# A change to a kernel

A Trainium2 kernel in raw Bass. Each change is traced through the code before it is run; then its result is given, and at the end why.

## The inputs

The reference program's inputs, by name, type and shape:

~~~text
x: float32 [4, 256, 64, 64]
L0_conv_Wq: float32 [32, 256]
L0_conv_Wk: float32 [32, 256]
L0_conv_Wv: float32 [256, 256]
L0_conv_Wo: float32 [256, 256]
L0_conv_gamma: float32 [1]
L1_conv_mag_w: float32 [256, 256]
L1_conv_mag_b: float32 [256]
L1_conv_phase_w: float32 [512, 512]
L1_conv_phase_b: float32 [512]
L1_conv_mag_gamma: float32 [256]
L1_conv_mag_beta: float32 [256]
L1_conv_mag_mean: float32 [256]
L1_conv_mag_var: float32 [256]
L1_conv_phase_gamma: float32 [512]
L1_conv_phase_beta: float32 [512]
L1_conv_phase_mean: float32 [512]
L1_conv_phase_var: float32 [512]
L1_conv_alpha: float32 [1]
~~~

## The kernel

This version passes the check below. Parts that the changes do not touch are left out, as marked.

~~~python
import concourse.bass as bass
from concourse import mybir
from contextlib import ExitStack
B, C, HW = 4, 256, 64 * 64
DQK = 32
CT = C // 128
CH = 512
NCH = HW // CH
MT = HW // 128
SUB = CH // 128
ALL = B * NCH
ROWS, WID = CH // 64, 64
LOWN = CH // 4
SCALE = DQK ** -0.5
EPS = 1e-5
SHIFT = 9.0
EVEN_FIRST = NCH // 2 + 1
UW = C + 1
LEAD = 2
ROUND_X, ROUND_CONV, SCAN, NEGATIVE = 9, 14, 12, 26
DOUBLE = (8, 10, 13, 15, 17, 24, 27)
MAXIMA = [(j, m) for j in range(SUB) for m in range(NCH)]
class Plan:
    def __init__(self, steps, before=None):
        self.numbered, self.number = {}, {}
        for t, tasks in sorted(steps.items()):
            self.numbered[t] = [(len(self.number) + i, task) for i, task in enumerate(tasks)]
            self.number.update({task: n for n, task in self.numbered[t]})
        self.uses = len(self.number) // 2
        assert len(self.number) % 2 == 0
        kind, turns = before or (None, 0)
        self.first = kind.first + turns if kind else 0
        self.start = kind.start + kind.uses * turns if kind else 0
def steps_with_maxima(steps):
    left = list(MAXIMA)
    for t in range(4, 29):
        for _ in range(2 if t in DOUBLE else 1):
            steps.setdefault(t, []).append(("max",) + left.pop(0))
    assert not left
    steps[29] = [("negmax",)]
    return steps
FULL = Plan(steps_with_maxima({0: [("kq",), ("u", 0)], 2: [("u", 1)], 5: [("y", 0)], 6: [("y", 1)], 19: [("low", 0)],
                               20: [("low", 1)], 21: [("high", 0)], 23: [("high", 1)]}))
LAST = Plan(steps_with_maxima({4: [("y", 0)], 5: [("y", 1)], 19: [("low", 0, 1)], 21: [("high", 0)], 23: [("high", 1)]}),
            before=(FULL, ALL - NCH))
FINAL = Plan({4: [("y", 0)], 5: [("y", 1)], 19: [("low", 0)], 20: [("low", 1)], 21: [("high", 0)], 23: [("high", 1)]},
             before=(LAST, NCH - 1))
TAIL = Plan({0: [("y", 0), ("y", 1), ("low", 0), ("low", 1), ("high", 0), ("high", 1)]}, before=(FINAL, 1))
MAXIMA_BY_KEYS = [(j, m) for m in range(NCH) for j in range(SUB)]
FIRST = [("wu", 0), ("wu", 1)] + [("max",) + jm for jm in MAXIMA_BY_KEYS] + [("negmax",)]
def attention_conv(nc, x, wqk, wv, wo, phase_w, mag_w, params, gamma, alpha, out, q_dram):
    f32, f32r, f16 = mybir.dt.float32, mybir.dt.float32r, mybir.dt.float16
    ALU, ACT, AX = mybir.AluOpType, mybir.ActivationFunctionType, mybir.AxisListType
# ... lines 54 to 57 left out
    with ctx:
        def sb(name, shape, dt=f32):
            return ctx.enter_context(nc.sbuf_tensor(name, shape, dt))
        def sem(name):
            return ctx.enter_context(nc.semaphore(name))
# ... lines 63 to 66 left out
        wkq = [sb(f"wkq{i}", [128, CT, 4 * DQK], f32r) for i in range(2)]
        wu = [sb(f"wu{i}", [128, CT, C], f32r) for i in range(2)]
        wp = [sb(f"wp{i}", [128, 2 * CT, C], f32r) for i in range(2)]
        wm = [sb(f"wm{i}", [128, CT, C], f32r) for i in range(2)]
        ident = sb("ident", [128, 128])
        par = sb("par", [128, 5, 2, CT])
        var = sb("var", [128, 2, CT])
        half = sb("half", [128, 2, CT])
        spare = sb("spare", [128, 4])
        quarter = sb("quarter", [128, 1])
        rstd = sb("rstd", [128, 2, CT])
        bnA = sb("bnA", [128, 2, CT])
        bnB = sb("bnB", [128, 2, CT])
        al1 = sb("al1", [128, 1])
# ... lines 81 to 89 left out
        xb, xr, xs = sb("xb", [128, CT, CH]), sb("xr", [128, CT, CH]), sb("xs", [128, CT, CH])
        xbh, xbl = sb("xbh", [128, CT, CH], f32r), sb("xbl", [128, CT, CH], f32r)
# ... lines 92 to 112 left out
        wraw_p = high[:, :, :, :].rearrange("p t r w -> p (t r w)").rearrange("p (t n) -> p t n", n=C)
        wraw_m = p32[:, 0, :].rearrange("p (t n) -> p t n", n=C)
        wraw_v = p32[:, 1, :].rearrange("p (t n) -> p t n", n=C)
        wraw_o = on[:, 0:CT, :]
        wraw_qk = on[:, CT:2 * CT, 0:2 * DQK]
        x0 = [buf.bitcast(f32)[:, 0:HW].rearrange("p (i t n) -> p i t n", t=CT, n=CH)
              for buf in (ul[1][:, :, :].rearrange("p m n -> p (m n)"), uh_flat[1][:, :])]
        odd_hi, odd_lo = [buf[:, :, 1:ROWS + 1, :].rearrange("p t r w -> p t (r w)") for buf in (hh, hl)]
        O = [ctx.enter_context(nc.psum_tensor(f"O{i}", [128, 512], f32)) for i in range(SUB)]
        S = [ctx.enter_context(nc.psum_tensor(f"S{i}", [128, 512], f32)) for i in range(2)]
        M = [ctx.enter_context(nc.psum_tensor(f"M{i}", [128, 512], f32)) for i in range(2)]
        PK = [[O[0], O[1], O[2]], [O[3], S[0], S[1]]]
        w_loaded, par_loaded = sem("w_loaded"), sem("par_loaded")
        x0_loaded = [sem(f"x0_loaded{c}") for c in range(NCH)]
        scan_loaded, scanned = [sem("scan_even_loaded"), sem("scan_odd_loaded")], sem("scanned")
        xb_loaded, xr_loaded, xs_loaded = sem("xb_loaded"), sem("xr_loaded"), sem("xs_loaded")
        x_hi, x_split = [sem("even_hi"), sem("odd_hi")], [sem("even_split"), sem("odd_split")]
        qsave_ready, qsave_free, qraw_loaded, qst_ready = sem("qsave_ready"), sem("qsave_free"), sem("qraw_loaded"), sem("qst_ready")
        consts, pool_step = sem("consts"), sem("pool_step")
        w_hi, w_split, wu_hi = sem("w_hi"), sem("w_split"), sem("wu_hi")
        bound, reduced, sstep, scaled, dstep = sem("bound"), sem("reduced"), sem("sstep"), sem("scaled"), sem("dstep")
        var_ready, bn_ready = sem("var_ready"), sem("bn_ready")
        proj_filled, proj_hi, proj_free = sem("proj_filled"), sem("proj_hi"), sem("proj_free")
# ... lines 136 to 147 left out
        low4_ready, rstd_ready, banks_set, pmax_reduced = sem("low4_ready"), sem("rstd_ready"), sem("banks_set"), sem("pmax_reduced")
        FB = (len(FIRST) + 1) // 2, len(FIRST) // 2
        def use(plan, g, n):
            return plan.uses * g + (FB[n % 2] + plan.start - plan.uses * plan.first + n // 2)
        def emptied(eng, plan, g, *tasks):
            for task in tasks:
                n = plan.number[task]
                eng.wait_ge(m_free[n % 2], use(plan, g, n) + 1)
        def kind_of(plan, kind):
            return [task for task in plan.number if task[0] == kind]
# ... lines 158 to 171 left out
        HR = ROWS // 2
        def rows(buf, t, r):
            return buf[:, t, :, :].rearrange("p (h two) (w s) -> p two h w s", two=2, s=2)[:, r]
        def spread(buf, t):
            return buf[:, t, :].rearrange("p (h w a) -> p h w a", h=HR, a=1).to_broadcast([128, HR, WID // 2, 2])
# ... lines 177 to 195 left out
        def low_conv_in(eng, ops, g):
            eng.wait_ge(hh_ready, g + 1)
            for t in range(CT):
                for r in (0, HR):
                    ops.tensor_tensor(hl[:, t, 1 + r:1 + r + HR, :], high[:, t, r:r + HR, :],
                                            hh[:, t, 1 + r:1 + r + HR, :].bitcast(f32), ALU.subtract)
            ops.tensor_tensor(hl[:, :, 0, :], high[:, :, ROWS - 1, :], hh[:, :, 0, :].bitcast(f32), ALU.subtract)
            ops.tensor_tensor(ll[:, :, :], low[:, :, :], lh[:, :, :].bitcast(f32), ALU.subtract).then_inc(conv_in, 1)
        block = ctx.enter_context(nc.Block())
        @block.sync
        def _(sp):
            sp.dma_start(wraw_v, wv.rearrange("(t p) n -> p t n", p=128)).then_inc(w_loaded, 16)
            sp.dma_start(wraw_o, wo.rearrange("(t p) n -> p t n", p=128)).then_inc(w_loaded, 16)
            sp.dma_start(wraw_qk, wqk.rearrange("(t p) n -> p t n", p=128)).then_inc(w_loaded, 16)
            for c in range(2):
                sp.dma_start(x0[c % 2][:, c // 2], x_v[0, c]).then_inc(x0_loaded[c], 16)
            sp.dma_start(wraw_p, phase_w.rearrange("(t p) n -> p t n", p=128)).then_inc(w_loaded, 16)
            sp.dma_start(wraw_m, mag_w.rearrange("(t p) n -> p t n", p=128)).then_inc(w_loaded, 16)
            sp.dma_start(par[:, :, :, :], params).then_inc(par_loaded, 16)
            sp.dma_start(gam[:, :], gamma.partition_broadcast(128)).then_inc(par_loaded, 16)
            sp.dma_start(al1[:, :], alpha.partition_broadcast(128)).then_inc(par_loaded, 16)
            for c in range(2, NCH):
                sp.dma_start(x0[c % 2][:, c // 2], x_v[0, c]).then_inc(x0_loaded[c], 16)
            sp.dma_start(xb[:, :, :], x_v[1, 0]).then_inc(xb_loaded, 16)
            def fetch_q(slot):
                for s in range(3):
                    src = q_dram[slot] if isinstance(slot, int) else q_dram[slot].rearrange("k q n -> (k q) n")
                    sp.dma_start(qraw[s * DQK:(s + 1) * DQK, :], src).then_inc(qraw_loaded, 16)
            for c in range(2):
                sp.dma_start((xr, xs)[c % 2][:, :, :], x_v[1, c]).then_inc(scan_loaded[c % 2], 16)
            for c in range(NCH):
                sp.wait_ge(qsave_ready, c + 1)
# ... lines 228 to 273 left out
        def _(pe):
            def wide(bank, stat, mov, last=None):
                products = [(a, b) for pa, pb in ((0, 0), (0, 1), (1, 0)) for a, b in zip(stat[pa], mov[pb])]
                for i, (a, b) in enumerate(products):
                    ins = nc.tensor.matmul(bank, a, b, start=(i == 0), stop=(i == len(products) - 1))
                return ins
            def project_kq(bank, xs):
                return wide(bank[:, :], [[wkq[v][:, t, :] for t in range(CT)] for v in range(2)],
                            [[xs[v][:, t, :] for t in range(CT)] for v in range(2)])
            def project_u(bank, xs, half_i):
                for m in range(2):
                    px = slice((2 * half_i + m) * 128, (2 * half_i + m + 1) * 128)
                    ins = wide(bank[:, m * C:(m + 1) * C], [[xs[v][:, t, px] for t in range(CT)] for v in range(2)],
                               [[wu[v][:, t, :] for t in range(CT)] for v in range(2)])
                return ins
            def transposed(bank, h):
                for j in range(SUB):
                    ins = nc.tensor.transpose(bank[:, j * 128:(j + 1) * 128], on[:, j, h * 128:(h + 1) * 128], ident[:, :])
                return ins
            def low_conv(bank, *tiles):
                for i, o in enumerate(tiles):
                    ins = wide(bank[:, i * LOWN:(i + 1) * LOWN],
                               [[wm[v][:, t, o * 128:(o + 1) * 128] for t in range(CT)] for v in range(2)],
                               [[(lh, ll)[v][:, t, :] for t in range(CT)] for v in range(2)])
                return ins
            def high_conv(bank, oh):
                return wide(bank[:, :], [[wp[v][:, s * CT + t, oh * 128:(oh + 1) * 128] for s in range(2) for t in range(CT)]
                                         for v in range(2)],
                            [[(hh, hl)[v][:, t, 1 - s:1 - s + ROWS, :].rearrange("p r w -> p (r w)")
                              for s in range(2) for t in range(CT)] for v in range(2)])
            def max_scores(bank, j, keys_at):
                return nc.tensor.matmul(bank[:, :], qst[:, j * 128:(j + 1) * 128], kst[0:96, keys_at],
                                        start=True, stop=True)
            def negmax_rows(bank):
                for j in range(SUB):
                    ins = nc.tensor.transpose(bank[:, j * 128:(j + 1) * 128],
                                              nmax[:, j:j + 1].to_broadcast([128, 128]), ident[:, :])
                return ins
            pe.wait_ge(w_loaded, 5 * 16)
            pe.wait_ge(consts, 1)
            for n in range(2):
                for t in range(CT):
                    ins = nc.tensor.matmul(M[n][:, 0:C], wraw_v[:, t, n * 128:(n + 1) * 128],
                                           wraw_o[:, t, :], start=(t == 0), stop=(t == CT - 1))
                ins.then_inc(m_filled[n], 1)
            nc.tensor.transpose(O[0][:, 0:128], ident[:, :], ident[:, :]).then_inc(pv_done, 1)
            pe.wait_ge(w_split, 1)
            for n in range(CT):
                pe.wait_ge(m_free[n], 1)
            def first_max(m, j):
                n = 2 + j
                pe.wait_ge(m_free[n % 2], SUB // 2 * m + n // 2)
                max_scores(M[n % 2], j, ds(m * CH, CH)).then_inc(m_filled[n % 2], 1)
            def first_projections(i, s, xs, with_maxima):
                m = 2 * i + s - 2
                pe.wait_ge(x_split[s], i + 1)
                pe.wait_ge(proj_free, 6 * i + 3 * s + 1)
                project_kq(PK[s][0], xs).then_inc(proj_filled, 1)
                if with_maxima:
                    first_max(m, 0)
                    first_max(m, 1)
                for hf in range(2):
                    project_u(PK[s][1 + hf], xs, hf).then_inc(proj_filled, 1)
                    if with_maxima:
                        first_max(m, 2 + hf)
            FIRST_X = ((0, (xbh, xbl)), (1, (odd_hi, odd_lo)))
            for s, xs in FIRST_X:
                first_projections(0, s, xs, False)
            pe.wait_ge(qst_ready, 1)
            with pe.Fori(1, NCH // 2) as i:
                for s, xs in FIRST_X:
                    first_projections(i, s, xs, True)
            pe.wait_ge(proj_free, 4 + 3 * NCH)
            for m in (NCH - 2, NCH - 1):
                for j in range(SUB):
                    first_max(m, j)
            n = len(FIRST) - 1
            pe.wait_ge(m_free[n % 2], n // 2)
            pe.wait_ge(nmax_ready, 1)
            negmax_rows(M[n % 2]).then_inc(m_filled[n % 2], 1)
            pe.wait_ge(m_free[0], FB[0])
            def scores(g, parity, t):
                if t >= LEAD:
                    pe.wait_ge(probs_ready, MT * g + t - 1)
                at = parity * HW + t * 128
                nc.tensor.matmul(S[t % 2][:, :], kst[:, at:at + 128], qcur[:, :],
                                 start=True, stop=True).then_inc(s_filled, 1)
            def tasks(g, plan, keys_next, t):
                for n, task in plan.numbered.get(t, []):
                    kind = task[0]
                    bank = M[n % 2]
                    pe.wait_ge(m_free[n % 2], use(plan, g, n))
                    if kind in ("kq", "u"):
                        pe.wait_ge(x_split[0], EVEN_FIRST + g)
                        ins = project_kq(bank, (xbh, xbl)) if kind == "kq" else project_u(bank, (xbh, xbl), task[1])
                    elif kind == "y":
                        pe.wait_ge(on_ready, g + 2)
                        ins = transposed(bank, task[1])
                    elif kind == "low":
# ... lines 373 to 414 left out
            for n, task in TAIL.numbered[0]:
                pe.wait_ge(m_free[n % 2], use(TAIL, ALL, n))
                if task[0] == "y":
                    pe.wait_ge(on_ready, ALL + 2)
                    ins = transposed(M[n % 2], task[1])
                elif task[0] == "low":
                    pe.wait_ge(conv_in, ALL + 1)
                    ins = low_conv(M[n % 2], *task[1:])
                else:
                    ins = high_conv(M[n % 2], task[1])
                ins.then_inc(m_filled[n % 2], 1)
        @block.scalar
        def _(act):
            act.wait_ge(w_loaded, 5 * 16)
            for s in range(4):
                src = slice(DQK, 2 * DQK) if s < 3 else slice(0, DQK)
                nc.scalar.activation(wkq[0][:, :, s * DQK:(s + 1) * DQK], wraw_qk[:, :, src], ACT.Copy)
            nc.scalar.activation(wp[0][:, :, :], wraw_p, ACT.Copy)
            nc.scalar.activation(wm[0][:, :, :], wraw_m, ACT.Copy).then_inc(w_hi, 1)
            for n in range(CT):
                act.wait_ge(m_filled[n], 1)
                nc.scalar.activation(wu[0][:, n, :], M[n][:, 0:C], ACT.Copy).then_inc(wu_hi, 1)
            for s, hi in ((0, xbh[:, :, :]), (1, odd_hi)):
                act.wait_ge(x0_loaded[s], 16)
                nc.scalar.activation(hi, x0[s][:, 0], ACT.Copy).then_inc(x_hi[s], 1)
            act.wait_ge(scaled, 1)
            for c in range(2, NCH):
                act.wait_ge(x0_loaded[c], 16)
            def take_projections(i, s):
                filled = 6 * i + 3 * s
                act.wait_ge(proj_filled, filled + 1)
                nc.scalar.activation(kst[0:96, ds((2 * i + s) * CH, CH)], PK[s][0][0:96, :], ACT.Copy).then_inc(proj_hi, 1)
                act.wait_ge(qsave_free, 16 * (2 * i + s + 1))
                nc.scalar.activation(qsave[96:128, :], PK[s][0][96:128, :], ACT.Copy).then_inc(qsave_ready, 1)
                for hf in range(2):
                    act.wait_ge(proj_filled, filled + 2 + hf)
                    nc.scalar.activation(uh[0][:, ds((2 * i + s) * SUB + 2 * hf, 2), 0:C],
                                         PK[s][1 + hf][:, :].rearrange("p (m n) -> p m n", n=C),
                                         ACT.Copy, scale=uscale[0][:, 0:1]).then_inc(proj_hi, 1)
            FIRST_HI = ((0, xbh[:, :, :]), (1, odd_hi))
            for s, hi in FIRST_HI:
                take_projections(0, s)
                nc.scalar.activation(hi, x0[s][:, 1], ACT.Copy).then_inc(x_hi[s], 1)
            act.wait_ge(qraw_loaded, 16 * 3)
            nc.scalar.activation(qst[:, :], qraw[:, :], ACT.Copy).then_inc(q_hi, 1)
            with act.Fori(1, NCH // 2 - 1) as i:
                for s, hi in FIRST_HI:
                    take_projections(i, s)
                    nc.scalar.activation(hi, x0[s][:, ds(i + 1, 1)].rearrange("p i t n -> p (i t) n"), ACT.Copy).then_inc(x_hi[s], 1)
            take_projections(NCH // 2 - 1, 0)
            act.wait_ge(xb_loaded, 16)
            nc.scalar.activation(xbh[:, :, :], xb[:, :, :], ACT.Copy).then_inc(x_hi[0], 1)
            take_projections(NCH // 2 - 1, 1)
            act.wait_ge(bn_ready, 1)
            act.wait_ge(banks_set, 1)
            def copy_out(g, j):
                if j < SUB - 1:
                    act.wait_ge(o_done, (SUB - 1) * g + j + 1)
                else:
                    act.wait_ge(pv_done, MT * g + 1)
                act.wait_ge(on_ready, g + 1)
                nc.scalar.activation(oraw[:, j, :], O[j][:, 0:UW], ACT.Copy).then_inc(o02_out, 1)
            def probabilities(g, t):
                act.wait_ge(s_filled, MT * g + t + 1)
                if t >= 4:
                    act.wait_ge(pv_done, MT * g + t - 2)
                nc.scalar.activation(ph[:, t % 4, :], S[t % 2][:, :], ACT.Exp, scale=SCALE)
                if t >= 2:
                    act.wait_ge(lo_ready, MT * g + t - 1)
                nc.scalar.activation(p32[:, t % 2, :], S[t % 2][:, :], ACT.Exp, scale=SCALE).then_inc(probs_ready, 1)
            def take(bank, task, g, parity, c):
                kind = task[0]
                if kind == "kq":
                    nc.scalar.activation(kst[0:96, ds(c * CH + (1 - parity) * HW, CH)], bank[0:96, :], ACT.Copy).then_inc(k_hi, 1)
                    act.wait_ge(qsave_free, 16 * (NCH + g + 1))
                    nc.scalar.activation(qsave[96:128, :], bank[96:128, :], ACT.Copy).then_inc(qsave_ready, 1)
                elif kind == "u":
                    nc.scalar.activation(uh[1 - parity][:, ds(c * SUB + 2 * task[1], 2), 0:C],
                                         bank[:, :].rearrange("p (m n) -> p m n", n=C),
                                         ACT.Copy, scale=uscale[1 - parity][:, 0:1]).then_inc(u_hi, 1)
            def norm_low(bank, g, tiles, free):
                act.wait_ge(out_ready, g + 1)
                for i, o in enumerate(tiles):
                    ins = nc.scalar.activation(zlow[:, o, :], bank[:, i * LOWN:(i + 1) * LOWN], ACT.Identity,
                                               scale=bnA[:, 0, o:o + 1], bias=bnB[:, 0, o:o + 1])
                ins.then_inc(free, 1)
            def norm_high(bank, g, o, free):
                act.wait_ge(out_stored, 16 * g + 16)
                nc.scalar.activation(z[:, o, :], bank[:, :], ACT.Identity, scale=bnA[:, 1, o:o + 1],
                                     bias=bnB[:, 1, o:o + 1]).then_inc(free, 1)
            def round_conv(g):
                act.wait_ge(high_ready, g + 2)
                nc.scalar.activation(hh[:, :, 1:ROWS + 1, :], high[:, :, :, :], ACT.Copy)
                nc.scalar.activation(hh[:, :, 0, :], high[:, :, ROWS - 1, :], ACT.Copy)
                nc.scalar.activation(lh[:, :, :], low[:, :, :], ACT.Copy).then_inc(hh_ready, 1)
# ... lines 510 to 538 left out
            def before_image(image, parity):
                act.wait_ge(scaled, image + 2)
# ... lines 541 to 552 left out
        def _(dve):
            chain = [0]
            def done(ins):
                chain[0] += 1
                ins.then_inc(dstep, 1)
                dve.wait_ge(dstep, chain[0])
            nc.vector.memset(half[:, :, :], -0.5).then_inc(on_ready, 1)
            nc.vector.memset(quarter[:, :], 0.25).then_inc(out_stored, 16)
            nc.vector.memset(uh[0][:, :, C:C + 1], 1.0).then_inc(qsave_free, 16)
            nc.vector.memset(ogain[:, :], 1.0).then_inc(xs_scanned, 1)
            nc.vector.memset(spare[:, 3:4], 0.0).then_inc(o_done, SUB - 1)
            dve.wait_ge(consts, 1)
            done(nc.vector.tensor_tensor(prod[:, :], ident[:, 96:97], ident[:, 97:98], ALU.add))
            nc.vector.tensor_scalar(kst[96:128, :], ident[96:128, 0:1].to_broadcast([32, 2 * HW]), 0.0,
                                    prod[96:128, 0:1], ALU.mult, ALU.add)
            done(nc.vector.tensor_scalar(losel[:, :], ident[:, 96:97], 1.0, None, ALU.subtract))
            dve.wait_ge(par_loaded, 3 * 16)
            done(nc.vector.tensor_scalar(var[:, :, :], par[:, 4, :, :], EPS, None, ALU.add))
            nc.vector.tensor_scalar(al1[:, :], al1[:, :], 1.0, None, ALU.subtract).then_inc(var_ready, 1)
            dve.wait_ge(rstd_ready, 1)
            done(nc.vector.tensor_tensor(bnA[:, :, :], par[:, 1, :, :], rstd[:, :, :], ALU.mult))
            done(nc.vector.tensor_tensor(bnB[:, :, :], par[:, 0, :, :], par[:, 3, :, :], ALU.subtract))
            done(nc.vector.tensor_tensor(bnB[:, :, :], bnB[:, :, :], bnA[:, :, :], ALU.mult))
            nc.vector.tensor_tensor(bnB[:, :, :], bnB[:, :, :], par[:, 2, :, :], ALU.add).then_inc(bn_ready, 1)
            dve.wait_ge(w_hi, 1)
            for s in range(4):
                src = slice(DQK, 2 * DQK) if s < 3 else slice(0, DQK)
                cols = slice(s * DQK, (s + 1) * DQK)
                nc.vector.tensor_tensor(wkq[1][:, :, cols], wraw_qk[:, :, src], wkq[0][:, :, cols].bitcast(f32), ALU.subtract)
            nc.vector.tensor_tensor(wp[1][:, :, :], wraw_p, wp[0][:, :, :].bitcast(f32), ALU.subtract)
            nc.vector.tensor_tensor(wm[1][:, :, :], wraw_m, wm[0][:, :, :].bitcast(f32), ALU.subtract).then_inc(w_split, 1)
            for n in range(CT):
                dve.wait_ge(wu_hi, n + 1)
                nc.vector.tensor_reduce(bnd[:, 1 + n:2 + n], M[n][:, 0:C], AX.X, ALU.max, apply_absolute_value=True)
                nc.vector.tensor_tensor(wu[1][:, n, :], M[n][:, 0:C], wu[0][:, n, :].bitcast(f32),
                                        ALU.subtract).then_inc(m_free[n], 1)
            def scan(at, xs, counted):
                nc.vector.tensor_reduce(at, xs.rearrange("p t n -> p (t n)"), AX.X, ALU.max,
                                        apply_absolute_value=True).then_inc(counted, 1)
            def find_scale(image, parity):
                nc.vector.tensor_reduce(bnd[:, 0:1], amax[:, parity, :], AX.X, ALU.max).then_inc(bound, 1)
                dve.wait_ge(reduced, image + 1)
                nc.vector.tensor_tensor(prod[:, :], bndall[:, 1:2], bndall[:, 2:3], ALU.max).then_inc(sstep, 1)
                dve.wait_ge(sstep, 3 * image + 1)
                nc.vector.tensor_tensor(prod[:, :], prod[:, :], bndall[:, 0:1], ALU.mult).then_inc(sstep, 1)
                dve.wait_ge(sstep, 3 * image + 2)
                nc.vector.tensor_scalar(prod[:, :], prod[:, :], C / 2.0 ** 15, 1e-30, ALU.mult, ALU.max).then_inc(sstep, 1)
                dve.wait_ge(sstep, 3 * image + 3)
                gain = ogain[:, ds(image, 1)]
                nc.vector.tensor_tensor(gain, prod[:, :], gam[:, :], ALU.mult)
                nc.vector.reciprocal(uscale[parity][:, :], prod[:, :]).then_inc(scaled, 1)
            def split_x(s, lo, xs, hi, count):
                dve.wait_ge(x_hi[s], count)
                nc.vector.tensor_tensor(lo, xs, hi.bitcast(f32), ALU.subtract).then_inc(x_split[s], 1)
            for c in range(NCH):
                dve.wait_ge(x0_loaded[c], 16)
                scan(amax[:, 0, c:c + 1], x0[c % 2][:, c // 2], scanned0)
                if c == 1:
                    split_x(0, xbl[:, :, :], x0[0][:, 0], xbh[:, :, :], 1)
                    split_x(1, odd_lo, x0[1][:, 0], odd_hi, 1)
            dve.wait_ge(scanned0, NCH)
            find_scale(0, 0)
            def take_projection(i, s, step):
                dve.wait_ge(proj_hi, 6 * i + 3 * s + step + 1)
                if step == 0:
                    keys = kst[32:64, ds((2 * i + s) * CH, CH)]
                    nc.vector.tensor_tensor(keys, PK[s][0][32:64, :], keys.bitcast(f32), ALU.subtract).then_inc(proj_free, 1)
                else:
                    tiles = ds((2 * i + s) * SUB + 2 * (step - 1), 2)
                    nc.vector.scalar_tensor_tensor(ul[0][:, tiles, :], PK[s][step][:, :].rearrange("p (m n) -> p m n", n=C),
                                                   uscale[0][:, 0:1], uh[0][:, tiles, 0:C], ALU.mult, ALU.subtract)\
                        .then_inc(proj_free, 1)
            def low_q(count):
                dve.wait_ge(q_hi, count)
                nc.vector.tensor_tensor(qst[64:96, :], qraw[64:96, :], qst[64:96, :].bitcast(f32),
                                        ALU.subtract).then_inc(qst_ready, 1)
            def partial_max(bank, j, m, free):
                nc.vector.tensor_reduce(pmax[:, j, ds(m, 1)], bank[:, :], AX.X, ALU.max).then_inc(free, 1)
            def maxima(count):
                nc.vector.tensor_reduce(nmax[:, :], pmax[:, :, :], AX.X, ALU.max, negate=True).then_inc(pmax_reduced, 1)
                dve.wait_ge(pmax_reduced, count)
                nc.vector.tensor_scalar(nmax[:, :], nmax[:, :], SHIFT / SCALE, None, ALU.add).then_inc(nmax_ready, 1)
            def finish_q(bank, count, free):
                dve.wait_ge(nhi_ready, count)
                nc.vector.tensor_copy(qcur[0:96, :], qst[:, :].bitcast(f32))
                nc.vector.scalar_tensor_tensor(qcur[96:128, :], nhi[96:128, :].bitcast(f32), losel[96:128, 0:1],
                                               bank[96:128, :], ALU.mult, ALU.add).then_inc(free, 1)
            def scan_next(i, s):
                dve.wait_ge(scan_loaded[s], (i + 1) * 16)
                scan(amax[:, 1, ds(2 * i + s, 1)], (xr, xs)[s][:, :, :], scanned)
            nc.vector.memset(spare[:, 2:3], 0.0).then_inc(proj_free, 4)
            def first_max(m, j):
                n = 2 + j
                dve.wait_ge(m_filled[n % 2], SUB // 2 * m + n // 2 + 1)
                partial_max(M[n % 2], j, m, m_free[n % 2])
            def first_chunk(i, s):
                for step in range(3):
                    take_projection(i, s, step)
                    for j in ((0, 1), (2,), (3,))[step]:
                        first_max(2 * i + s - 2, j)
            for s in range(2):
                for step in range(3):
# ... lines 655 to 657 left out
            with dve.Fori(1, NCH // 2) as i:
                for s in range(2):
                    first_chunk(i, s)
                    scan_next(i, s)
            dve.wait_ge(proj_free, 4 + 3 * NCH)
            nc.vector.memset(uh[1][:, :, C:C + 1], 1.0)
            for j in range(SUB):
# ... lines 665 to 676 left out
            def copy_out(g, j):
                if j < SUB - 1:
                    dve.wait_ge(o_done, (SUB - 1) * g + j + 1)
                else:
                    dve.wait_ge(pv_done, MT * g + 1)
                dve.wait_ge(on_ready, g + 1)
                nc.vector.tensor_copy(oraw[:, j, :], O[j][:, 0:UW]).then_inc(o13_out, 1)
            def normalise(g):
                dve.wait_ge(o02_out, 2 * g + 2)
                dve.wait_ge(o13_out, 2 * g + 2)
                nc.vector.reciprocal(rs[:, :], oraw[:, :, C]).then_inc(rs_step, 1)
                dve.wait_ge(rs_step, 2 * g + 1)
                gain = ogain[:, B - 1:B] if isinstance(g, int) else ogain[:, ds((g + (ALL - 1)) % ALL // NCH, 1)]
                nc.vector.tensor_tensor(rs[:, :], rs[:, :], gain.to_broadcast([128, SUB]), ALU.mult).then_inc(rs_step, 1)
                dve.wait_ge(rs_step, 2 * g + 2)
                for j in range(SUB):
                    ins = nc.vector.tensor_scalar(on[:, j, :], oraw[:, j, 0:C], rs[:, j:j + 1], None, ALU.mult)
                ins.then_inc(on_ready, 1)
            def low_probabilities(g, t):
                dve.wait_ge(probs_ready, MT * g + t + 1)
                nc.vector.tensor_tensor(pl[:, t % 4, :], p32[:, t % 2, :], ph[:, t % 4, :], ALU.subtract).then_inc(lo_ready, 1)
            def add_residual(bank, g, h, free):
                if h == 0:
                    dve.wait_ge(xr_loaded, 16 * g + 16)
                    dve.wait_ge(high_ready, g + 1)
                nc.vector.tensor_tensor(y[:, h, :, :].rearrange("p r w -> p (r w)"), bank[:, :], xr[:, h, :],
                                        ALU.add).then_inc(free, 1)
            def negative_parts(plan, g):
                emptied(dve, plan, g, *kind_of(plan, "low"))
                nc.vector.tensor_scalar(zlneg[:, :, :], zlow[:, :, :], 0.0, al1[:, 0:1], ALU.min, ALU.mult)
                emptied(dve, plan, g, *kind_of(plan, "high"))
                nc.vector.tensor_scalar(zneg[:, :, :], z[:, :, :], 0.0, al1[:, 0:1], ALU.min, ALU.mult).then_inc(zneg_ready, 1)
# ... lines 709 to 753 left out
            def before_image(image, parity):
                dve.wait_ge(xs_scanned, image * NCH + 1)
                find_scale(image + 1, 1 - parity)
# ... lines 757 to 769 left out
            for o in range(CT):
                emptied(dve, TAIL, ALL, ("high", o))
                nc.vector.tensor_scalar(zneg[:, o, :], z[:, o, :], 0.0, al1[:, 0:1], ALU.min, ALU.mult).then_inc(zneg_ready, 1)
                dve.wait_ge(zneg_ready, ALL + 2 + o)
                nc.vector.tensor_tensor(z[:, o, :], z[:, o, :], zneg[:, o, :], ALU.add).then_inc(prelu_ready, 1)
                dve.wait_ge(prelu_ready, ALL + 2 + o)
                zr = z[:, o, :].rearrange("p (h two w s) -> p two h w s", h=HR, two=2, s=2)
# ... lines 777 to 780 left out
        def _(pool):
            nc.gpsimd.memset(ident[:, :], 0.0).then_inc(pool_step, 1)
            pool.wait_ge(pool_step, 1)
            nc.gpsimd.affine_select(out=ident[:, :], in_=ident[:, :], compare_op=ALU.not_equal, fill=1.0, base=0,
                                    pattern=[[-1, 128]], channel_multiplier=1).then_inc(consts, 1)
            nc.gpsimd.memset(spare[:, 0:1], 0.0).then_inc(out_ready, 1)
            nc.gpsimd.memset(spare[:, 1:2], 0.0).then_inc(high_ready, 1)
            pool.wait_ge(var_ready, 1)
            nc.gpsimd.tensor_tensor(rstd[:, :, :], var[:, :, :], half[:, :, :], ALU.pow).then_inc(rstd_ready, 1)
            def low_x(s, lo, xs, hi, count):
                pool.wait_ge(x_hi[s], count)
                for t in range(CT):
                    for px in (slice(0, CH // 2), slice(CH // 2, CH)):
                        ins = nc.gpsimd.tensor_tensor(lo[:, t, px], xs[:, t, px], hi[:, t, px].bitcast(f32), ALU.subtract)
                ins.then_inc(x_split[s], 1)
            def low_x0(c):
                s = c % 2
                xs = x0[s][:, c // 2] if c < NCH else xb[:, :, :]
                low_x(s, (xbl[:, :, :], odd_lo)[s], xs, (xbh[:, :, :], odd_hi)[s], c // 2 + 1)
            def reduce_bound(image):
                pool.wait_ge(bound, image + 1)
                nc.gpsimd.tensor_tensor(bndspare[:, :], bnd[:, 0:1], bnd[:, 0:1], ALU.add)
                nc.gpsimd.partition_all_reduce(bndall[:, :], bnd[:, :], 128, bass.bass_isa.ReduceOp.max).then_inc(reduced, 1)
            reduce_bound(0)
            for c in range(2, NCH + 1):
                low_x0(c)
            def add_up(g):
                pool.wait_ge(zneg_ready, g + 1)
                nc.gpsimd.tensor_tensor(zlow[:, :, :], zlow[:, :, :], zlneg[:, :, :], ALU.add)
                for t in range(CT):
                    for px in (slice(0, CH // 2), slice(CH // 2, CH)):
                        ins = nc.gpsimd.tensor_tensor(z[:, t, px], z[:, t, px], zneg[:, t, px], ALU.add)
                ins.then_inc(prelu_ready, 1)
                pool.wait_ge(prelu_ready, g + 1)
                for t in range(CT):
                    zr = z[:, t, :].rearrange("p (h two w s) -> p two h w s", h=HR, two=2, s=2)
                    for r in range(2):
                        ins = nc.gpsimd.tensor_tensor(zr[:, r], zr[:, r], spread(zlow, t), ALU.add)
                ins.then_inc(out_ready, 1)
            def turn(g, parity, c, plan, scans):
                split_frequencies(pool, nc.gpsimd, plan, g)
                if plan is FULL:
                    low_x(0, xbl, xb, xbh, g + EVEN_FIRST + 1)
                low_conv_in(pool, nc.gpsimd, g)
                add_up(g)
            turns(pool, turn, lambda image, parity: reduce_bound(image + 1))
def kernel(**inputs):
# ... lines 828 to 845 left out
    for name, v in laid.items():
        v = np.ascontiguousarray(v)
        arrays[f"in_{name}"] = v
        args.append(nc.dram_tensor(f"in_{name}", v.shape, mybir.dt.from_np(v.dtype), kind="ExternalInput").ap())
    args.append(nc.dram_tensor("out_y", (B, C, HW), mybir.dt.float32, kind="ExternalOutput").ap())
    args.append(nc.dram_tensor("q_scratch", (NCH, DQK, CH), mybir.dt.float32, kind="Internal").ap())
# ... lines 852 to 855 left out
~~~

## The check

Each version is built for the chip and then run in the instruction-level simulator with its race detector on. The run must end, and the outputs must be finite and agree with the reference within bounds. A version can fail by a data race, a semaphore race, a deadlock, NaN or inf, wrong values, a read of memory that it has not written, or a refusal by the build. The simulator fills memory that was never written with NaN and refuses most reads of bytes that still belong to an earlier tile.

## Change 1, to the kernel above

~~~diff
--- before.py
+++ after.py
@@ -122,14 +122,15 @@
         S = [ctx.enter_context(nc.psum_tensor(f"S{i}", [128, 512], f32)) for i in range(2)]
         M = [ctx.enter_context(nc.psum_tensor(f"M{i}", [128, 512], f32)) for i in range(2)]
         PK = [[O[0], O[1], O[2]], [O[3], S[0], S[1]]]
-        w_loaded, par_loaded = sem("w_loaded"), sem("par_loaded")
+        w_loaded, conv_w_loaded, par_loaded = sem("w_loaded"), sem("conv_w_loaded"), sem("par_loaded")
         x0_loaded = [sem(f"x0_loaded{c}") for c in range(NCH)]
         scan_loaded, scanned = [sem("scan_even_loaded"), sem("scan_odd_loaded")], sem("scanned")
         xb_loaded, xr_loaded, xs_loaded = sem("xb_loaded"), sem("xr_loaded"), sem("xs_loaded")
         x_hi, x_split = [sem("even_hi"), sem("odd_hi")], [sem("even_split"), sem("odd_split")]
         qsave_ready, qsave_free, qraw_loaded, qst_ready = sem("qsave_ready"), sem("qsave_free"), sem("qraw_loaded"), sem("qst_ready")
         consts, pool_step = sem("consts"), sem("pool_step")
-        w_hi, w_split, wu_hi = sem("w_hi"), sem("w_split"), sem("wu_hi")
+        conv_w_split = sem("conv_w_split")
+        w_hi, conv_w_hi, w_split, wu_hi = sem("w_hi"), sem("conv_w_hi"), sem("w_split"), sem("wu_hi")
         bound, reduced, sstep, scaled, dstep = sem("bound"), sem("reduced"), sem("sstep"), sem("scaled"), sem("dstep")
         var_ready, bn_ready = sem("var_ready"), sem("bn_ready")
         proj_filled, proj_hi, proj_free = sem("proj_filled"), sem("proj_hi"), sem("proj_free")
@@ -209,11 +210,11 @@
             sp.dma_start(wraw_qk, wqk.rearrange("(t p) n -> p t n", p=128)).then_inc(w_loaded, 16)
             for c in range(2):
                 sp.dma_start(x0[c % 2][:, c // 2], x_v[0, c]).then_inc(x0_loaded[c], 16)
-            sp.dma_start(wraw_p, phase_w.rearrange("(t p) n -> p t n", p=128)).then_inc(w_loaded, 16)
-            sp.dma_start(wraw_m, mag_w.rearrange("(t p) n -> p t n", p=128)).then_inc(w_loaded, 16)
             sp.dma_start(par[:, :, :, :], params).then_inc(par_loaded, 16)
             sp.dma_start(gam[:, :], gamma.partition_broadcast(128)).then_inc(par_loaded, 16)
             sp.dma_start(al1[:, :], alpha.partition_broadcast(128)).then_inc(par_loaded, 16)
+            sp.dma_start(wraw_p, phase_w.rearrange("(t p) n -> p t n", p=128)).then_inc(conv_w_loaded, 16)
+            sp.dma_start(wraw_m, mag_w.rearrange("(t p) n -> p t n", p=128)).then_inc(conv_w_loaded, 16)
             for c in range(2, NCH):
                 sp.dma_start(x0[c % 2][:, c // 2], x_v[0, c]).then_inc(x0_loaded[c], 16)
             sp.dma_start(xb[:, :, :], x_v[1, 0]).then_inc(xb_loaded, 16)
@@ -309,7 +310,7 @@
                     ins = nc.tensor.transpose(bank[:, j * 128:(j + 1) * 128],
                                               nmax[:, j:j + 1].to_broadcast([128, 128]), ident[:, :])
                 return ins
-            pe.wait_ge(w_loaded, 5 * 16)
+            pe.wait_ge(w_loaded, 3 * 16)
             pe.wait_ge(consts, 1)
             for n in range(2):
                 for t in range(CT):
@@ -317,7 +318,7 @@
                                            wraw_o[:, t, :], start=(t == 0), stop=(t == CT - 1))
                 ins.then_inc(m_filled[n], 1)
             nc.tensor.transpose(O[0][:, 0:128], ident[:, :], ident[:, :]).then_inc(pv_done, 1)
-            pe.wait_ge(w_split, 1)
+            pe.wait_ge(w_split, 4)
             for n in range(CT):
                 pe.wait_ge(m_free[n], 1)
             def first_max(m, j):
@@ -334,8 +335,9 @@
                     first_max(m, 1)
                 for hf in range(2):
                     project_u(PK[s][1 + hf], xs, hf).then_inc(proj_filled, 1)
-                    if with_maxima:
-                        first_max(m, 2 + hf)
+                if with_maxima:
+                    first_max(m, 2)
+                    first_max(m, 3)
             FIRST_X = ((0, (xbh, xbl)), (1, (odd_hi, odd_lo)))
             for s, xs in FIRST_X:
                 first_projections(0, s, xs, False)
@@ -351,6 +353,7 @@
             pe.wait_ge(m_free[n % 2], n // 2)
             pe.wait_ge(nmax_ready, 1)
             negmax_rows(M[n % 2]).then_inc(m_filled[n % 2], 1)
+            pe.wait_ge(conv_w_split, CT)
             pe.wait_ge(m_free[0], FB[0])
             def scores(g, parity, t):
                 if t >= LEAD:
@@ -425,27 +428,29 @@
                 ins.then_inc(m_filled[n % 2], 1)
         @block.scalar
         def _(act):
-            act.wait_ge(w_loaded, 5 * 16)
+            act.wait_ge(w_loaded, 3 * 16)
             for s in range(4):
                 src = slice(DQK, 2 * DQK) if s < 3 else slice(0, DQK)
-                nc.scalar.activation(wkq[0][:, :, s * DQK:(s + 1) * DQK], wraw_qk[:, :, src], ACT.Copy)
-            nc.scalar.activation(wp[0][:, :, :], wraw_p, ACT.Copy)
-            nc.scalar.activation(wm[0][:, :, :], wraw_m, ACT.Copy).then_inc(w_hi, 1)
+                nc.scalar.activation(wkq[0][:, :, s * DQK:(s + 1) * DQK], wraw_qk[:, :, src], ACT.Copy).then_inc(w_hi, 1)
             for n in range(CT):
                 act.wait_ge(m_filled[n], 1)
                 nc.scalar.activation(wu[0][:, n, :], M[n][:, 0:C], ACT.Copy).then_inc(wu_hi, 1)
             for s, hi in ((0, xbh[:, :, :]), (1, odd_hi)):
                 act.wait_ge(x0_loaded[s], 16)
                 nc.scalar.activation(hi, x0[s][:, 0], ACT.Copy).then_inc(x_hi[s], 1)
-            act.wait_ge(scaled, 1)
+            act.wait_ge(conv_w_loaded, 2 * 16)
+            nc.scalar.activation(wp[0][:, :, :], wraw_p, ACT.Copy)
+            nc.scalar.activation(wm[0][:, :, :], wraw_m, ACT.Copy).then_inc(conv_w_hi, 1)
             for c in range(2, NCH):
                 act.wait_ge(x0_loaded[c], 16)
-            def take_projections(i, s):
+            def take_projections(i, s, first=False):
                 filled = 6 * i + 3 * s
                 act.wait_ge(proj_filled, filled + 1)
                 nc.scalar.activation(kst[0:96, ds((2 * i + s) * CH, CH)], PK[s][0][0:96, :], ACT.Copy).then_inc(proj_hi, 1)
                 act.wait_ge(qsave_free, 16 * (2 * i + s + 1))
                 nc.scalar.activation(qsave[96:128, :], PK[s][0][96:128, :], ACT.Copy).then_inc(qsave_ready, 1)
+                if first:
+                    act.wait_ge(scaled, 1)
                 for hf in range(2):
                     act.wait_ge(proj_filled, filled + 2 + hf)
                     nc.scalar.activation(uh[0][:, ds((2 * i + s) * SUB + 2 * hf, 2), 0:C],
@@ -453,7 +458,7 @@
                                          ACT.Copy, scale=uscale[0][:, 0:1]).then_inc(proj_hi, 1)
             FIRST_HI = ((0, xbh[:, :, :]), (1, odd_hi))
             for s, hi in FIRST_HI:
-                take_projections(0, s)
+                take_projections(0, s, first=(s == 0))
                 nc.scalar.activation(hi, x0[s][:, 1], ACT.Copy).then_inc(x_hi[s], 1)
             act.wait_ge(qraw_loaded, 16 * 3)
             nc.scalar.activation(qst[:, :], qraw[:, :], ACT.Copy).then_inc(q_hi, 1)
@@ -465,6 +470,7 @@
             act.wait_ge(xb_loaded, 16)
             nc.scalar.activation(xbh[:, :, :], xb[:, :, :], ACT.Copy).then_inc(x_hi[0], 1)
             take_projections(NCH // 2 - 1, 1)
+            act.wait_ge(conv_w_split, CT)
             act.wait_ge(bn_ready, 1)
             act.wait_ge(banks_set, 1)
             def copy_out(g, j):
@@ -560,27 +566,18 @@
             nc.vector.memset(quarter[:, :], 0.25).then_inc(out_stored, 16)
             nc.vector.memset(uh[0][:, :, C:C + 1], 1.0).then_inc(qsave_free, 16)
             nc.vector.memset(ogain[:, :], 1.0).then_inc(xs_scanned, 1)
+            nc.vector.memset(spare[:, 2:3], 0.0).then_inc(proj_free, 4)
             nc.vector.memset(spare[:, 3:4], 0.0).then_inc(o_done, SUB - 1)
             dve.wait_ge(consts, 1)
             done(nc.vector.tensor_tensor(prod[:, :], ident[:, 96:97], ident[:, 97:98], ALU.add))
             nc.vector.tensor_scalar(kst[96:128, :], ident[96:128, 0:1].to_broadcast([32, 2 * HW]), 0.0,
                                     prod[96:128, 0:1], ALU.mult, ALU.add)
             done(nc.vector.tensor_scalar(losel[:, :], ident[:, 96:97], 1.0, None, ALU.subtract))
-            dve.wait_ge(par_loaded, 3 * 16)
-            done(nc.vector.tensor_scalar(var[:, :, :], par[:, 4, :, :], EPS, None, ALU.add))
-            nc.vector.tensor_scalar(al1[:, :], al1[:, :], 1.0, None, ALU.subtract).then_inc(var_ready, 1)
-            dve.wait_ge(rstd_ready, 1)
-            done(nc.vector.tensor_tensor(bnA[:, :, :], par[:, 1, :, :], rstd[:, :, :], ALU.mult))
-            done(nc.vector.tensor_tensor(bnB[:, :, :], par[:, 0, :, :], par[:, 3, :, :], ALU.subtract))
-            done(nc.vector.tensor_tensor(bnB[:, :, :], bnB[:, :, :], bnA[:, :, :], ALU.mult))
-            nc.vector.tensor_tensor(bnB[:, :, :], bnB[:, :, :], par[:, 2, :, :], ALU.add).then_inc(bn_ready, 1)
             dve.wait_ge(w_hi, 1)
             for s in range(4):
                 src = slice(DQK, 2 * DQK) if s < 3 else slice(0, DQK)
                 cols = slice(s * DQK, (s + 1) * DQK)
-                nc.vector.tensor_tensor(wkq[1][:, :, cols], wraw_qk[:, :, src], wkq[0][:, :, cols].bitcast(f32), ALU.subtract)
-            nc.vector.tensor_tensor(wp[1][:, :, :], wraw_p, wp[0][:, :, :].bitcast(f32), ALU.subtract)
-            nc.vector.tensor_tensor(wm[1][:, :, :], wraw_m, wm[0][:, :, :].bitcast(f32), ALU.subtract).then_inc(w_split, 1)
+                nc.vector.tensor_tensor(wkq[1][:, :, cols], wraw_qk[:, :, src], wkq[0][:, :, cols].bitcast(f32), ALU.subtract).then_inc(w_split, 1)
             for n in range(CT):
                 dve.wait_ge(wu_hi, n + 1)
                 nc.vector.tensor_reduce(bnd[:, 1 + n:2 + n], M[n][:, 0:C], AX.X, ALU.max, apply_absolute_value=True)
@@ -601,17 +598,20 @@
                 gain = ogain[:, ds(image, 1)]
                 nc.vector.tensor_tensor(gain, prod[:, :], gam[:, :], ALU.mult)
                 nc.vector.reciprocal(uscale[parity][:, :], prod[:, :]).then_inc(scaled, 1)
-            def split_x(s, lo, xs, hi, count):
-                dve.wait_ge(x_hi[s], count)
-                nc.vector.tensor_tensor(lo, xs, hi.bitcast(f32), ALU.subtract).then_inc(x_split[s], 1)
             for c in range(NCH):
                 dve.wait_ge(x0_loaded[c], 16)
                 scan(amax[:, 0, c:c + 1], x0[c % 2][:, c // 2], scanned0)
-                if c == 1:
-                    split_x(0, xbl[:, :, :], x0[0][:, 0], xbh[:, :, :], 1)
-                    split_x(1, odd_lo, x0[1][:, 0], odd_hi, 1)
+            dve.wait_ge(par_loaded, 3 * 16)
             dve.wait_ge(scanned0, NCH)
             find_scale(0, 0)
+            dve.wait_ge(par_loaded, 3 * 16)
+            done(nc.vector.tensor_scalar(var[:, :, :], par[:, 4, :, :], EPS, None, ALU.add))
+            nc.vector.tensor_scalar(al1[:, :], al1[:, :], 1.0, None, ALU.subtract).then_inc(var_ready, 1)
+            dve.wait_ge(rstd_ready, 1)
+            done(nc.vector.tensor_tensor(bnA[:, :, :], par[:, 1, :, :], rstd[:, :, :], ALU.mult))
+            done(nc.vector.tensor_tensor(bnB[:, :, :], par[:, 0, :, :], par[:, 3, :, :], ALU.subtract))
+            done(nc.vector.tensor_tensor(bnB[:, :, :], bnB[:, :, :], bnA[:, :, :], ALU.mult))
+            nc.vector.tensor_tensor(bnB[:, :, :], bnB[:, :, :], par[:, 2, :, :], ALU.add).then_inc(bn_ready, 1)
             def take_projection(i, s, step):
                 dve.wait_ge(proj_hi, 6 * i + 3 * s + step + 1)
                 if step == 0:
@@ -640,7 +640,6 @@
             def scan_next(i, s):
                 dve.wait_ge(scan_loaded[s], (i + 1) * 16)
                 scan(amax[:, 1, ds(2 * i + s, 1)], (xr, xs)[s][:, :, :], scanned)
-            nc.vector.memset(spare[:, 2:3], 0.0).then_inc(proj_free, 4)
             def first_max(m, j):
                 n = 2 + j
                 dve.wait_ge(m_filled[n % 2], SUB // 2 * m + n // 2 + 1)
@@ -648,7 +647,7 @@
             def first_chunk(i, s):
                 for step in range(3):
                     take_projection(i, s, step)
-                    for j in ((0, 1), (2,), (3,))[step]:
+                    for j in ((0, 1), (), (2, 3))[step]:
                         first_max(2 * i + s - 2, j)
             for s in range(2):
                 for step in range(3):
@@ -785,8 +784,6 @@
                                     pattern=[[-1, 128]], channel_multiplier=1).then_inc(consts, 1)
             nc.gpsimd.memset(spare[:, 0:1], 0.0).then_inc(out_ready, 1)
             nc.gpsimd.memset(spare[:, 1:2], 0.0).then_inc(high_ready, 1)
-            pool.wait_ge(var_ready, 1)
-            nc.gpsimd.tensor_tensor(rstd[:, :, :], var[:, :, :], half[:, :, :], ALU.pow).then_inc(rstd_ready, 1)
             def low_x(s, lo, xs, hi, count):
                 pool.wait_ge(x_hi[s], count)
                 for t in range(CT):
@@ -801,7 +798,17 @@
                 pool.wait_ge(bound, image + 1)
                 nc.gpsimd.tensor_tensor(bndspare[:, :], bnd[:, 0:1], bnd[:, 0:1], ALU.add)
                 nc.gpsimd.partition_all_reduce(bndall[:, :], bnd[:, :], 128, bass.bass_isa.ReduceOp.max).then_inc(reduced, 1)
+            low_x0(0)
+            low_x0(1)
             reduce_bound(0)
+            pool.wait_ge(var_ready, 1)
+            nc.gpsimd.tensor_tensor(rstd[:, :, :], var[:, :, :], half[:, :, :], ALU.pow).then_inc(rstd_ready, 1)
+            pool.wait_ge(conv_w_hi, 1)
+            for i in range(CT):
+                for t in (2 * i, 2 * i + 1):
+                    nc.gpsimd.tensor_tensor(wp[1][:, t, :], wraw_p[:, t, :], wp[0][:, t, :].bitcast(f32), ALU.subtract)
+                nc.gpsimd.tensor_tensor(wm[1][:, i, :], wraw_m[:, i, :], wm[0][:, i, :].bitcast(f32),
+                                        ALU.subtract).then_inc(conv_w_split, 1)
             for c in range(2, NCH + 1):
                 low_x0(c)
             def add_up(g):
~~~

### Trace

1. The hunks, in order.
 - Semaphores: `conv_w_loaded`, `conv_w_split` and `conv_w_hi` are new.
 - Sync: the loads of `wraw_p` (in `high`) and `wraw_m` (in `p32[:, 0]`) move after `par`, `gam`, `al1` and count on `conv_w_loaded`.
 - Tensor: start wait `w_loaded` 80 becomes 48; `w_split` 1 becomes 4; maxima 2 and 3 move after both `project_u` calls; `conv_w_split >= CT` is added after `negmax_rows`.
 - Scalar: start wait 48; `w_hi` increments on each of four `wkq[0]` slices; the `wp[0]` and `wm[0]` copies move after the first `x_hi`, signalling `conv_w_hi`; the `scaled` wait moves into the first `take_projections`; a `conv_w_split` wait is added.
 - Vector: the `proj_free` memset moves up; the batch-norm block moves after `find_scale(0, 0)`; the `wkq[1]` subtracts each increment `w_split`; the `wp[1]`/`wm[1]` subtracts and `split_x` go; maxima order becomes `((0, 1), (), (2, 3))`.
 - Pool: `low_x0(0)` and `low_x0(1)` come first, `rstd` moves later, and `wp[1]`/`wm[1]` are formed here.

2. Loads. The three remaining `w_loaded` DMAs are `wraw_v`, `wraw_o`, `wraw_qk`, so 48 is the full count. By the Trainium skill's DMA page, for DMAs in flight together on one semaphore only the full increment of all of them proves that the data landed; 48 is full, as is `conv_w_loaded` at `2 * 16`. The five early readers (PE on `wraw_v`/`wraw_o`, Scalar and Vector on `wraw_qk`) need just those three. This closes.

3. Does the Vector wait for `w_hi` still cover what it reads? Scalar now does, for s = 0..3, `nc.scalar.activation(wkq[0][:, :, s * DQK:(s + 1) * DQK], ...).then_inc(w_hi, 1)`. After s = 0 `w_hi` is 1, and after s = 3 it is 4. Formerly the single increment sat on the `wm[0]` copy, behind all four slices, so 1 meant everything.
 Vector keeps `dve.wait_ge(w_hi, 1)`, once, before its loop. The loop body holds `src`, `cols` and the `tensor_tensor` only, with no wait in it.
 - Trip s = 0 reads `wkq[0][:, :, 0:32]`: covered by 1.
 - Trip s = 1 reads columns 32:64, which Scalar writes in the activation whose completion makes `w_hi` 2. Nothing waits for 2.
 - Trip s = 3 reads columns 96:128, whose write makes `w_hi` 4. Nothing waits for 4.

4. Could another edge order those reads? Vector's earlier waits are `consts` (Pool) and its own `dstep`; neither comes from Scalar. The old `par_loaded` and `rstd_ready` waits that stood before are gone from there, and they would not have ordered Scalar either. The next Scalar-sourced wait, `wu_hi`, comes after the loop. The kst fill of 8192 columns probably delays Vector past the short copies in practice, but that is timing and not an order: the architecture page says engines run in parallel and synchronise only through semaphores. So the reads of slices 1 to 3 are unordered against Scalar's writes. The same bytes are involved, written by one engine and read by another. The suspicion stands.

5. Is `w_hi` or `w_split` a semaphore race instead? `w_hi` is incremented by Scalar alone, in queue order (strict FIFO by the PSUM page); `w_split` by Vector alone. PE waits for 4, the whole count. No other engine can meet these waits.

6. Does PE get whole `wkq[0]`? It waits `w_split >= 4`, which carries Vector's knowledge of only `w_hi >= 1`. It next waits `m_free[n]`, which follows Vector's `wu_hi` wait, and Scalar issues `wu[0]` after all four slices. So PE is ordered behind them.

7. Splits of the first x chunks. `low_x0(0)` waits `x_hi[0] >= 1`, writes `xbl` from `x0[0][:, 0]`; `low_x0(1)` likewise writes `odd_lo`. Each increments `x_split[s]` once, replacing `split_x`. `low_x0(2)` waits `x_hi[0] >= 2`, which Scalar gives after `take_projections(0, 0)` has seen all three `proj_filled`, so PE has finished with `xbl`. Loading of `x0` is known through Scalar's `x0_loaded[s]` wait. This closes.

8. Deadlock walk. Scalar copies `wkq`, then `wu[0]` after PE's two M products, then the two `x_hi`. Pool passes `low_x0(0)` and `low_x0(1)`, then waits `bound`. Vector scans all chunks and gives `bound`; Pool gives `reduced`; Vector gives `scaled` and then `var_ready`; Pool gives `rstd_ready`. Scalar's `conv_w_hi` depends on loads only. PE's first projections need `x_split` 1 and `proj_free` 1, then 4, both met by the moved memset's 4. Scalar's `scaled` wait is met without Scalar's help. No cycle appears.

9. Is `uscale[0]` safe? The only early reader is the `uh[0]` copy, after `act.wait_ge(scaled, 1)`; later calls sit behind it on Scalar. `gam` is covered by the added `par_loaded` wait of 48 before `find_scale`. `var` is written through `done` before `var_ready`, and `half` earlier on Vector. These close.

10. Maxima. PE issues kq, max 0, max 1, u 0, u 1, max 2, max 3; Vector takes steps 0, maxima 0 and 1, steps 1 and 2, maxima 2 and 3. For m = 0, max 2 waits `m_free[0] >= 2`: one from `wu[1]`, one from max 0. For m = 5 it waits 12: 1 + 2·5 + 1. Both sides agree.

11. Conv weights on Pool. Four `wp[1]` parts and two `wm[1]` parts each run after `conv_w_hi`, with all operands in SBUF, which Pool can reach. `conv_w_split` reaches 2 = `CT`; PE and Scalar wait for 2, the latter before `probabilities` overwrites `p32[:, 0]`. Pool's own overwrite of `high` would come from `split_frequencies`, whose body is left out, so nothing is concluded from it.

12. Weighing. Steps 7 to 10 close, and step 11 leaves no fault in view. Step 3 leaves a read of three quarters of `wkq[0]` ordered only by the first slice's increment, in code that runs near the start. Values may well come out right when Scalar happens to be ahead, but the detector judges order, so the forecast is a data race on `wkq[0]` between Scalar's copies and Vector's subtracts. Any doubt lies in whether the detector credits a semaphore value already at 4.

Verdict before the run: it fails with a data race (chance of passing: 12 in 100).

### Result

The version failed with a data race.

~~~text
RaceCondition: Single-core race (core 0)
READ(wkq0) without proper synchronization with prior op WRITE(wkq0) which is Activation instruction #2, but this READ is only synchronized with Activation instructions through #1.
Prior Instruction I-4515 : ACT Activation out=[dt.float32r@wkq0_set+32:[[256, 128], [128, 2], [1, 32]]] in=[dt.float32@on_set+544:[[1024, 128], [256, 2], [1, 32]], 0, 1, 0] func=ActivationFunctionType.Copy  update:S[w_hi]++1
Current Instruction I-6160 : DVE TensorTensor out=[dt.float32r@wkq1_set+32:[[256, 128], [128, 2], [1, 32]]] in=[dt.float32@on_set+544:[[1024, 128], [256, 2], [1, 32]], dt.float32@wkq0_set+32:[[256, 128], [128, 2], [1, 32]]] op=AluOpType.subtract  update:S[w_split]++1
~~~

## Trying a fix

Step 3 found this fault. The message's prior WRITE(wkq0) at offset 32 is Activation #2, the s = 1 slice; the DVE read of it is synchronized only through #1, from `dve.wait_ge(w_hi, 1)`. Trip s needs a count of s + 1, which keeps the split slice by slice.

~~~diff
--- before.py
+++ after.py
@@ -574,6 +574,6 @@
                                     prod[96:128, 0:1], ALU.mult, ALU.add)
             done(nc.vector.tensor_scalar(losel[:, :], ident[:, 96:97], 1.0, None, ALU.subtract))
-            dve.wait_ge(w_hi, 1)
             for s in range(4):
+                dve.wait_ge(w_hi, s + 1)
                 src = slice(DQK, 2 * DQK) if s < 3 else slice(0, DQK)
                 cols = slice(s * DQK, (s + 1) * DQK)
~~~

Scalar increments `w_hi` once per slice in queue order, so counts 1 to 4 cover the four reads, and its copies wait only for `w_loaded`, so no cycle arises. The later increments are ordered after the counted ones. `w_split` still reaches 4. The first race may have hidden another: the moved batch-norm block, `low_x0(0)`, `low_x0(1)` and the Pool's convolution weights are still unproven, and left-out lines touch their buffers. Their printed waits close, so passing is likely. Chance of passing: 86 in 100.

The patched version passed the check.

The pass confirms the missing counts on `w_hi` as the fault. The patched version was not run on a chip, and no run tested the moved batch-norm block or the Pool splits alone. The patch cures the fault and gives up nothing: each read waits for its own slice. The forecast's "left-out lines touch their buffers" rests on lines that are not printed. The one wait could instead stay before the loop with the count 4.

## Why change 1 failed

The Trainium skill's architecture page gives the rule: engines run in parallel and only semaphores order them. Before the change the one increment of `w_hi` sat on the `wm[0]` copy, behind all four slices, so the wait for 1 covered them. A chip could be harmed too: if Vector ran ahead, `wkq[1]` would be formed from a slice of `wkq[0]` not yet written (not run).

The trace in hindsight. The forecast was right, and step 3 decided it. Step 2 miscounts: its "five early readers" are four reads by three engines in its own list, though its closing stands. Step 6 holds. Step 9's "The only early reader" holds for Scalar's `uh[0]` copy but omits Vector's `ul[0]` read of `uscale[0]`; that one waits for the `proj_hi` increment of the matching `uh[0]` copy, which Scalar makes after its `scaled` wait, so no fault hides there. Step 8 has two false sentences. Scalar's `conv_w_hi` does not depend "on loads only": its copies stand in Scalar's queue behind the waits on `m_filled`, which PE gives. Scalar's `scaled` wait is not met "without Scalar's help": Vector first needs `w_hi` and `wu_hi`, and Pool needs `x_hi` for `low_x0(0)` and `low_x0(1)` before `reduce_bound(0)`. Scalar gives all of these earlier in its own queue, and PE's two M products wait only for `w_loaded` and `consts`, so there is still no cycle. Step 11 rightly concluded nothing about the overwrite of `high`, since the body of `split_frequencies` is left out. The message credits the read only through #1, the value waited for, but it does not print what `w_hi` held at the wait, so step 12's doubt whether the detector credits a value already at 4 is not fully settled. The patched version's pass also supports the closings of steps 7 to 10 in the simulator.

To carry over. When one completion signal is split into an increment per piece, recount every wait on it: a wait for 1 that covered the whole buffer now covers only the first piece, so a reader of all pieces must wait for the full count, or, where the increments come in a known order, for each piece's own count before reading that piece, unless another edge already orders it behind the rest, as step 6 found for PE.
